# A change to a kernel

A Trainium2 kernel in raw Bass. Each change is traced through the code before it is run; then its result is given, and at the end why.

## The inputs

The reference program's inputs, by name, type and shape:

~~~text
x: float32 [6250, 256]
src: int32 [100000]
dst: int32 [100000]
edge_attr_4: float32 [100000, 4]
edge_attr_8: float32 [100000, 8]
node_vec1: float32 [6250, 1]
L0_gnn_W_gc: float32 [256, 256]
L0_gnn_b_gc: float32 [256]
L0_gnn_W_res: float32 [256, 256]
L0_gnn_b_res: float32 [256]
L0_gnn_Wg: float32 [256, 64]
L0_gnn_bg: float32 [64]
L0_gnn_w1: float32 [64, 256, 512]
L0_gnn_b1: float32 [64, 512]
L0_gnn_w2: float32 [64, 512, 256]
L0_gnn_b2: float32 [64, 256]
L0_gnn_gamma: float32 [256]
L0_gnn_beta: float32 [256]
L1_gnn_w_neigh: float32 [256, 256]
L1_gnn_w_self: float32 [256, 256]
L1_gnn_b_self: float32 [256]
L2_gnn_W_conv: float32 [256, 128]
L2_gnn_b_conv: float32 [128]
L2_gnn_W_lin: float32 [128, 256]
L2_gnn_b_lin: float32 [256]
L3_gnn_sc_w0: float32 [64, 64]
L3_gnn_sc_w1: float32 [64, 64]
L3_gnn_lin1_w0: float32 [64, 64]
L3_gnn_lin1_w1: float32 [64, 64]
L3_gnn_fc_w1: float32 [8, 64]
L3_gnn_fc_w2: float32 [64, 256]
L3_gnn_lin2_w00: float32 [64, 64]
L3_gnn_lin2_w01: float32 [64, 64]
L3_gnn_lin2_w10: float32 [64, 64]
L3_gnn_lin2_w11: float32 [64, 64]
~~~

## The kernel

This version passes the check below. Parts that the changes do not touch are left out, as marked.

~~~python
from contextlib import ExitStack
import numpy as np
import concourse.bass as bass
from concourse import mybir
F32 = mybir.dt.float32
I32 = mybir.dt.int32
U32 = mybir.dt.uint32
BF16 = mybir.dt.bfloat16
ALU = mybir.AluOpType
ACT = mybir.ActivationFunctionType
AX_X = mybir.AxisListType.X
ds = bass.ds
N = 6250
E = 100000
D = 256
P = 125
T = N // P
Q = 128
# ... lines 19 to 24 stand in the diff
CAP = 1024
MT = -(-((2 * N + X_EXP * (Q - 1)) // Q) // 6) * 6
TOK_ROWS = MT * Q
# ... lines 28 to 34 stand in the diff
    def __call__(self, ins):
        self.n += 1
        ins.then_inc(self.sem, 1)
        self.eng.wait_ge(self.sem, self.base + self.n)
def for_tiles(eng, count, body, ahead=(), ring=2):
    def step(t, b, first, last_b):
        for lead, f in ahead:
            if last_b is None or last_b + lead < ring:
                f(t + lead, (b + lead) % ring, first and b + lead < ring)
        body(t, b, first)
# ... lines 45 to 51 left out
    if count > 2 * ring:
        with eng.Fori(1, count // ring - 1) as i:
            for b in range(ring):
                step(ring * i + b, b, False, None)
    for b in range(ring):
# ... lines 57 to 62 stand in the diff
    def __init__(self, nc, ctx, a):
        self.nc, self.a = nc, a
        def sb(name, shape, dt=F32):
            return ctx.enter_context(nc.sbuf_tensor(name, shape, dt))
        self.x = sb("x_res", [P, T, D])
        self.acc_full = sb("acc", [Q, T * 2 * D])
        self.acc = self.acc_full[0:P, :]
        self.src_w = sb("src_w", [Q, 2 * WINDOWS], I32)
        self.dst_w = sb("dst_w", [Q, 2 * WINDOWS])
# ... lines 72 to 78 stand in the diff
        self.deg_in = sb("deg_in", [P, T])
        self.ra = sb("ra", [P, T])
        self.rb = sb("rb", [P, T])
        self.rc = sb("rc", [P, T])
        self.stats = sb("stats", [P, T, 6])
        self.mv = sb("mv", [P, T, 2])
        self.rstd = sb("rstd", [P, T])
        self.nmr = sb("nmr", [P, T])
        self.eps = sb("eps", [Q, 1])
        self.bank = [ctx.enter_context(nc.psum_tensor(f"bank{i}", [Q, 512], F32)) for i in range(8)]
# ... lines 89 to 91 left out
    def phase(self, name):
        return Phase(self, name)
class Phase:
    def __init__(self, net, name):
        self.net, self.nc, self.name = net, net.nc, name
# ... lines 97 to 105 left out
    def sb(self, name, shape, dt=F32):
        return self.ctx.enter_context(self.nc.sbuf_tensor(f"{self.name}_{name}", shape, dt))
    def sem(self, name):
        sem = self.nc.alloc_semaphore(f"{self.name}_{name}")
        self.net.used.append(sem)
        return sem
    def block(self):
        return self.nc.Block()
# ... lines 114 to 120 left out
def split_node(step, dve, ids, tile, lane, whole):
# ... lines 122 to 124 left out
    step(dve.scalar_tensor_tensor(lane, tile, -float(P), lane, ALU.mult, ALU.add))
    low = whole.bitcast(F32)
    step(dve.tensor_scalar(low, lane, 0.0, None, ALU.is_lt))
    step(dve.tensor_tensor(tile, tile, low, ALU.subtract))
    step(dve.scalar_tensor_tensor(lane, low, float(P), lane, ALU.mult, ALU.add))
    step(dve.tensor_scalar(low, lane, float(P), None, ALU.is_ge))
    step(dve.tensor_tensor(tile, tile, low, ALU.add))
    step(dve.scalar_tensor_tensor(lane, low, -float(P), lane, ALU.mult, ALU.add))
def prepare(net):
    nc, a = net.nc, net.a
    COLS = 8
# ... lines 136 to 162 stand in the diff
                pool.memset(net.ones[:, :], 1.0).then_inc(s_const, 1)
# ... lines 164 to 212 stand in the diff
                                         ALU.mult, ALU.add).then_inc(s_pairs, 1)
# ... lines 214 to 258 stand in the diff
        s_own, s_own2 = ph.sem("own"), ph.sem("own2")
        with ph.block() as block:
            @block.vector
            def _(dve):
                with dve.Fori(0, T) as t:
# ... lines 264 to 269 left out
                dve.wait_ge(s_root, 1)
# ... lines 271 to 275 left out
            def _(act):
                act.wait_ge(s_var, T)
                act.activation(net.rstd[:, :], net.mv[:, :, 1], ACT.Sqrt, bias=net.eps[0:P, :]).then_inc(s_root, 1)
                factors(None, None, act, s_own, s_own2)
def node_row(view, t):
    return view[:, ds(t, 1), :].rearrange("p a d -> p (a d)")
def write_table(net, tag, table, scale, bias):
    with net.phase(tag) as ph:
        row = [ph.sb(f"row{b}", [P, D]) for b in (0, 1)]
        s_row, s_out = ph.sem("row"), [ph.sem("out0"), ph.sem("out1")]
        with ph.block() as block:
            @block.scalar
            def _(act):
                def body(t, b, first):
                    if not first:
                        act.wait_ge(s_out[b], (t - b) * 8)
                    act.activation(row[b][:, :], node_row(net.x, t), ACT.Relu, bias=bias[:, ds(t, 1)],
                                   scale=scale[:, ds(t, 1)]).then_inc(s_row, 1)
                for_tiles(act, T, body)
            @block.sync
            def _(sp):
                def body(t, b, first):
                    sp.wait_ge(s_row, t + 1)
                    sp.dma_start(table[ds(P * t, P), :], row[b][:, :]).then_inc(s_out[b], 16)
                for_tiles(sp, T, body)
                for b in (0, 1):
# ... lines 302 to 307 stand in the diff
    LEAD = 2
    with net.phase(tag) as ph:
        msg = [ph.sb(f"msg{r}", [Q, width]) for r in range(SLOTS)]
        hot = [ph.sb(f"hot{r}", [Q, P]) for r in range(SLOTS)]
        idx = [ph.sb(f"idx{g}", [Q, 4], I32) for g in range(GROUPS)]
        s_idx, s_idle = ph.sem("idx"), ph.sem("idle")
        s_msg = [ph.sem(f"msg{r}") for r in range(SLOTS)]
        s_hot, s_sum, s_add, s_clear = ph.sem("hot"), ph.sem("sum"), ph.sem("add"), ph.sem("clear")
        if clear is not None:
            zero, s_zero, s_filled = ph.sb("zero", [Q, 6 * D]), ph.sem("zero"), ph.sem("filled")
        with ph.block() as block:
            @block.gpsimd
            def _(pool):
                with pool.Fori(0, STEPS) as i:
                    for g in range(GROUPS):
                        pool.wait_ge(s_idx, GROUPS * i + g + 1)
                        carry_wait(pool, s_idle)
                        for r in range(4 * g, 4 * g + 4):
                            pool.indirect_dma_start(
                                out=msg[r][:, :], out_offset=None, in_=table[:, :],
                                in_offset=bass.IndirectOffsetOnAxis(ap=idx[g][:, r % 4:r % 4 + 1], axis=0),
                            ).then_inc(s_msg[r], 16)
            @block.vector
            def _(dve):
                def stage(i, g):
                    dve.wait_ge(s_sum, WPI * i + 2 * g + 2)
                    dve.tensor_copy(idx[g][:, :].bitcast(F32),
                                    net.src_w[:, ds(2 * WPI * i + 4 * g, 4)].bitcast(F32)).then_inc(s_idx, 1)
                    for r in range(4 * g, 4 * g + 4):
                        dve.tensor_scalar(hot[r][:, :], net.iota_i[:, 0:P],
                                          net.dst_w[:, ds(2 * WPI * i + r, 1)], None,
                                          ALU.is_equal).then_inc(s_hot, 1)
                def add(i, w):
                    tile = dve.value_load(net.win_tab[0:1, ds(WPI * i + w, 1)], min_val=0, max_val=T - 1)
# ... lines 342 to 347 stand in the diff
                        add(i, 2 * g)
                        add(i, 2 * g + 1)
                        if g + LEAD < GROUPS:
                            stage(i, g + LEAD)
                        elif not last:
                            stage(i + 1, g + LEAD - GROUPS)
                dve.memset(net.acc[:, 0:T * width], 0.0).then_inc(s_clear, 1)
# ... lines 355 to 358 left out
                with dve.Fori(0, STEPS - 1) as i:
# ... lines 360 to 362 left out
            def _(pe):
                pe.sem_inc(s_sum, WPI)
                with pe.Fori(0, STEPS) as i:
                    for w in range(WPI):
                        for r in (2 * w, 2 * w + 1):
# ... lines 368 to 374 stand in the diff
                def _(act):
                    act.activation(zero[:, :], net.iota_i[:, 0:1].broadcast_to([Q, 6 * D]), ACT.Copy,
                                   scale=0.0).then_inc(s_zero, 1)
                @block.sync
                def _(sp):
                    sp.wait_ge(s_zero, 1)
                    with sp.Fori(0, MT // 6) as g:
                        sp.dma_start(clear[ds(6 * Q * g, 6 * Q), :].rearrange("(p r) d -> p (r d)", p=Q),
                                     zero[:, :]).then_inc(s_filled, 16)
                    sp.wait_ge(s_filled, 16 * (MT // 6))
def node_stage(net, tag, chunks, load, stage, products, finish, steps=0, store=None):
    with net.phase(tag) as ph:
        rows = [ph.sb(f"rows{b}", [P, chunks * Q]) for b in (0, 1)]
        cols = [ph.sb(f"cols{b}", [Q, chunks, P]) for b in (0, 1)]
        turned, product = net.bank[0:2], net.bank[2:4]
        s_w, s_staged, s_turned, s_copied = ph.sem("w"), ph.sem("staged"), ph.sem("turned"), ph.sem("copied")
        s_product, s_finished, s_step = ph.sem("product"), ph.sem("finished"), ph.sem("step")
# ... lines 392 to 394 left out
        with ph.block() as block:
            @block.sync
            def _(sp):
                load(sp, ph, s_w)
                if store:
                    def body(t, b, first):
                        sp.wait_ge(s_finished, t + 1)
                        store(sp, t, b).then_inc(s_stored[b], 16)
                    for_tiles(sp, T, body)
                    for b in (0, 1):
                        sp.wait_ge(s_stored[b], 16 * (T // 2))
            @block.scalar
            def _(act):
                def body(t, b, first):
                    if not first:
                        act.wait_ge(s_turned, t - 1)
                    stage(act, t, rows[b]).then_inc(s_staged, 1)
                for_tiles(act, T, body)
            @block.tensor
            def _(pe):
                def turn(t, b, first):
                    pe.wait_ge(s_staged, t + 1)
                    for c in range(chunks):
                        mm = pe.transpose(turned[b][:, c * P:(c + 1) * P], rows[b][:, c * Q:(c + 1) * Q],
# ... lines 419 to 449 left out
        for name, _, pairs in items:
# ... lines 451 to 460 left out
def experts(net, buf, outb, exp_row):
    nc, a = net.nc, net.a
    xm = net.acc_view(D)
    with ExitStack() as ctx:
        def sb(name, shape, dt=F32):
            return ctx.enter_context(nc.sbuf_tensor(f"moe_{name}", shape, dt))
# ... lines 467 to 502 left out
            past, tiles_bc, start = ph.sb("past", [X_EXP, MT]), ph.sb("tiles_bc", [X_EXP, P]), ph.sb("start", [P, X_EXP])
# ... lines 504 to 507 left out
                                                       ph.sem("end"), ph.sem("past"))
            s_rows, s_diff, s_exp, s_zero = ph.sem("rows"), ph.sem("diff"), ph.sem("exp"), ph.sem("zero")
# ... lines 510 to 530 left out
                def _(act):
                    act.wait_ge(s_diff, 1)
                    act.activation(gate[:, :, 1], diff[:, :], ACT.Exp).then_inc(s_exp, 1)
# ... lines 534 to 582 left out
            s_row, s_to, s_sent = ph.sem("row"), ph.sem("to"), [ph.sem("sent0"), ph.sem("sent1")]
            with ph.block() as block:
                @block.scalar
                def _(act):
                    def body(t, b, first):
                        if not first:
                            act.wait_ge(s_sent[b], (t - b) * 16)
                        act.activation(row[b][:, :], node_row(xm, t), ACT.Copy).then_inc(s_row, 1)
                    for_tiles(act, T, body)
                @block.vector
                def _(dve):
                    def body(t, b, first):
                        if not first:
                            dve.wait_ge(s_sent[b], (t - b) * 16)
                        dve.tensor_copy(to[b][:, :].bitcast(F32), node_row(put, t).bitcast(F32)).then_inc(s_to, 1)
                    for_tiles(dve, T, body)
# ... lines 599 to 612 left out
        with net.phase("ffn") as ph:
            R = RING = 6
            KD, KH = D // Q, HID // Q
# ... lines 616 to 628 left out
            s_turned, s_copied, s_hidden, s_gelu = ph.sem("turned"), ph.sem("copied"), ph.sem("hidden"), ph.sem("gelu")
            s_product, s_res, s_stored = ph.sem("product"), ph.sem("res"), [ph.sem("st0"), ph.sem("st1")]
# ... lines 631 to 644 left out
                def _(pool):
                    def body(t, b, first):
                        e = pool.value_load(exp_tab[0:1, ds(t, 1)], min_val=0, max_val=X_EXP - 1)
                        r = b % R
                        if not (first and b < R):
                            pool.wait_ge(s_res, t - R + 1)
                        pool.dma_start(rows[r][:, :], buf[ds(Q * t, Q), :]).then_inc(s_in[r], 16)
                        pool.dma_start(b1[r][:, :], a["L0_gnn_b1"][ds(e, 1)].rearrange("e (p c) -> p (e c)", c=KH)).then_inc(s_in[r], 16)
                        pool.dma_start(b2[r][:, :], a["L0_gnn_b2"][ds(e, 1)].broadcast_to([Q, D])).then_inc(s_in[r], 16)
                    for_tiles(pool, MT, body, ring=RING)
# ... lines 655 to 716 left out
        with net.phase("take") as ph:
            R = 2
# ... lines 719 to 721 left out
            s_of, s_got, s_y, s_step = ph.sem("of"), [ph.sem("got0"), ph.sem("got1")], ph.sem("y"), ph.sem("step")
            with ph.block() as block:
                @block.gpsimd
                def _(pool):
                    def body(t, b, first):
                        pool.wait_ge(s_of, t + 1)
                        carry_wait(pool, s_idle)
                        for k in (0, 1):
                            pool.indirect_dma_start(
                                out=got[b][k][:, :], out_offset=None, in_=outb[:, :],
                                in_offset=bass.IndirectOffsetOnAxis(ap=of[b][:, k:k + 1], axis=0),
                            ).then_inc(s_got[b], 16)
                    for_tiles(pool, T, body)
# ... lines 735 to 756 left out
        s_w, s_part, s_all, s_step, s_yc, s_sq = (ph.sem("w"), ph.sem("part"), ph.sem("all"), ph.sem("step"),
                                                  ph.sem("yc"), ph.sem("sq"))
        s_var, s_root = ph.sem("var"), ph.sem("root")
# ... lines 760 to 762 left out
            def _(sp):
                sp.dma_start(gamma[:, :], row_of(a["L0_gnn_gamma"])).then_inc(s_w, 16)
                sp.dma_start(beta[:, :], row_of(a["L0_gnn_beta"])).then_inc(s_w, 16)
            @block.tensor
            def _(pe):
                for k in (0, 1):
                    pe.wait_ge(s_part, k + 1)
                    pe.matmul(net.bank[k][0:P, 0:D], net.ones[0:P, 0:P], part[:, :], start=True, stop=True).then_inc(s_all, 1)
            @block.scalar
            def _(act):
                act.wait_ge(s_yc, 1)
                act.activation(sq, y, ACT.Square).then_inc(s_sq, 1)
                act.wait_ge(s_var, 1)
                act.activation(scale[:, :], scale[:, :], ACT.Sqrt).then_inc(s_root, 1)
# ... lines 777 to 795 left out
def tensor_product_edges(net, table):
    nc, a = net.nc, net.a
    acc = net.acc_view(2 * D)
    R = 8
    HALVES = 2 * WINDOWS
    with net.phase("tp") as ph:
        attr = [ph.sb(f"attr{w}", [Q, 2, 4]) for w in range(R // 2)]
        scal = [ph.sb(f"scal{w}", [8, WIN]) for w in range(R // 2)]
        fc1, fc2 = ph.sb("fc1", [8, MUL]), ph.sb("fc2", [MUL, 4, MUL])
        hid = [ph.sb(f"hid{w}", [MUL, WIN]) for w in (0, 1)]
        src = [ph.sb(f"src{r}", [Q, D]) for r in range(R)]
        idx = [ph.sb(f"idx{w}", [Q, 2], I32) for w in range(R // 2)]
        hot = [ph.sb(f"hot{r}", [Q, P]) for r in range(R)]
        hots = [ph.sb(f"hots{r}", [Q, 4, P]) for r in (0, 1)]
        msg = [ph.sb(f"msg{r}", [Q, BL, MUL]) for r in (0, 1)]
        s_fc, s_fcs, s_attr = ph.sem("fc"), ph.sem("fcs"), [ph.sem(f"attr{w}") for w in range(R // 2)]
        s_idx, s_src, s_idle = ph.sem("idx"), [ph.sem(f"src{r}") for r in range(R)], ph.sem("idle")
        s_z, s_hid, s_w = ph.sem("z"), ph.sem("hid"), ph.sem("w")
        s_hot, s_hots, s_msg, s_half, s_add = ph.sem("hot"), ph.sem("hots"), ph.sem("msg"), ph.sem("half"), ph.sem("add")
        s_zero = ph.sem("zero")
# ... lines 816 to 821 left out
        with ph.block() as block:
            @block.sync
            def _(sp):
                sp.dma_start(fc1[:, :], a["L3_gnn_fc_w1"][:, :]).then_inc(s_fc, 16)
                for k, of in enumerate(fc2_of):
                    sp.dma_start(fc2[:, k, :], a["L3_gnn_fc_w2"][:, of * MUL:(of + 1) * MUL]).then_inc(s_fc, 16)
                def body(h, b, first):
                    if b % 2:
                        return
                    w = b // 2
                    e0 = sp.value_load(net.win_tab[0:1, ds(WINDOWS + window(h, b), 1)], min_val=0, max_val=E)
# ... lines 833 to 840 stand in the diff
                def body(h, b, first):
                    if b % 2 == 0:
                        pool.wait_ge(s_idx, h + 2)
                        carry_wait(pool, s_idle)
                    pool.indirect_dma_start(
                        out=src[b][:, :], out_offset=None, in_=table[:, :],
                        in_offset=bass.IndirectOffsetOnAxis(ap=idx[b // 2][:, b % 2:b % 2 + 1], axis=0)).then_inc(s_src[b], 16)
                for_tiles(pool, HALVES, body, ring=R)
            @block.scalar
            def _(act):
                def hidden(h, b, first):
# ... lines 852 to 857 left out
                    act.activation(hid[w][:, :], zb[w][0:MUL, 0:WIN], ACT.Silu, scale=8 ** -0.5).then_inc(s_hid, 2)
                def body(h, b, first):
                    act.wait_ge(s_hot, h + 1)
                    act.wait_ge(s_attr[b // 2], 4 * (h - b) + 32)
# ... lines 862 to 869 left out
            def _(pe):
                def first_product(h, b, first):
# ... lines 872 to 874 left out
                    pe.wait_ge(s_attr[w], 4 * (h - b) + 32)
# ... lines 876 to 885 left out
                def body(h, b, first):
# ... lines 887 to 895 left out
                    for c in range(3):
                        mm = pe.matmul(out[:, 4 + c:8:3 - c, :], hots[j][:, 1 + c, :], m[:, 4:6 + c:1 + c, :],
# ... lines 898 to 903 left out
            def _(dve):
                dve.memset(net.acc[:, :], 0.0).then_inc(s_zero, 1)
                dve.wait_ge(s_fc, 16 * 5)
                dve.tensor_scalar(fc2[:, 0:3, :], fc2[:, 0:3, :], 1.679 * MUL ** -0.5, None, ALU.mult).then_inc(s_fcs, 1)
                dve.tensor_scalar(fc2[:, 3, :], fc2[:, 3, :], 1.679 * MUL ** -0.5 * 3 ** -0.5, None, ALU.mult).then_inc(s_fcs, 1)
                def stage(h, b, first):
                    if b % 2 == 0:
                        if not fresh(first, b, R):
                            dve.wait_ge(s_half, h - R + 2)
                        dve.tensor_copy(idx[b // 2][:, :].bitcast(F32),
                                        net.src_w[:, ds(h, 2)].bitcast(F32)).then_inc(s_idx, 2)
                    dve.tensor_scalar(hot[b][:, :], net.iota_i[:, 0:P], net.dst_w[:, ds(h, 1)], None,
                                      ALU.is_equal).then_inc(s_hot, 1)
# ... lines 917 to 923 left out
                def body(h, b, first):
# ... lines 925 to 931 left out
                    sv = src[b][:, :].rearrange("p (b n) -> p b n", n=MUL)
                    dve.tensor_tensor(m[:, 0:8:4, :], wv[:, 0:2, :], sv[:, 0:1, :].broadcast_to([Q, 2, MUL]), ALU.mult)
                    quad = m.rearrange("p (g k) n -> p g k n", g=2)[:, :, 1:4, :]
                    dve.tensor_tensor(quad, bc(wv[:, 2:4, :], 2, [Q, 2, 3, MUL]),
                                      bc(sv[:, 1:4, :], 1, [Q, 2, 3, MUL]), ALU.mult).then_inc(s_msg, 1)
                    if j == 0 and not fresh(first, b, 2):
                        add(h - 2, window(h, b) - 1, (b // 2 + 1) % 2, fresh(first, b, 4))
# ... lines 939 to 946 stand in the diff
        table0, table1 = dram(nc, "table0", [N, D]), dram(nc, "table1", [N, D])
# ... lines 948 to 953 stand in the diff
                                  scale=net.rstd[:, ds(t, 1)])
        def four_products(pe, cols, po):
            for c in range(4):
                mm = pe.matmul(po[0:P, 0:D], cols[:, c, :], net.got["w"][:, c, :], start=(c == 0), stop=(c == 3))
# ... lines 958 to 976 stand in the diff
        def finish0(dve, step, t, b, po):
            row = node_row(acc256, t)
            step(dve.tensor_tensor(row, po[0:P, 0:D], net.got["b1"][:, :], ALU.add))
            return dve.tensor_tensor(row, row, net.got["b2"][:, :], ALU.add)
# ... lines 981 to 1002 left out
        def factors2(step, dve, act, s1, s2):
            if act:
                act.wait_ge(s2, 1)
                act.activation(net.ra[:, :], net.ra[:, :], ACT.Sqrt).then_inc(s1, 1)
            else:
                dve.tensor_scalar(net.ra[:, :], net.deg_in[:, :], 1.0, None, ALU.add).then_inc(s2, 1)
                dve.wait_ge(s1, 1)
                step(dve.reciprocal(net.ra[:, :], net.ra[:, :]))
        layer_stats(net, "ln2", factors2)
        with ExitStack() as c2:
# ... lines 1013 to 1015 left out
            def products2(pe, cols, po):
                for c in (0, 1):
                    mm = pe.matmul(po[0:P, 0:half], cols[:, c, :], net.got["w"][:, c, :], start=(c == 0), stop=(c == 1))
# ... lines 1019 to 1048 left out
        with ExitStack() as c3:
# ... lines 1050 to 1056 left out
            def products3(pe, cols, po):
                w = net.got["w"]
                for c in (0, 1):
                    pe.matmul(po[0:P, c * Q:(c + 1) * Q], cols[:, c, :], w[:, c, :], start=(c == 0), stop=True,
                              skip_group_check=True)
                    mm = pe.matmul(po[0:P, D + c * Q:D + (c + 1) * Q], cols[:, c, :], w[:, 2 + c, :], start=False,
# ... lines 1063 to 1077 left out
        with ExitStack() as c4:
            row4 = [c4.enter_context(nc.sbuf_tensor(f"row4_{b}", [P, D], F32)) for b in (0, 1)]
            def stage4(act, t, rows):
                of = node_row(acc512, t).rearrange("p (b u) -> p b u", u=MUL)
                to = rows[:, :].rearrange("p (b u) -> p b u", u=MUL)
# ... lines 1083 to 1086 left out
            def products4(pe, cols, po):
                w = net.got["w"]
                for c in range(4):
                    mm = pe.matmul(po[0:P, c * MUL:(c + 1) * MUL], cols[:, c, :], w[:, min(c, 1), :], start=(c == 0),
                                   stop=True, skip_group_check=True)
                return mm
            def finish4(dve, step, t, b, po):
                xr = node_row(net.x, t)
                sc = net.rc[:, ds(t, 1)]
                dve.scalar_tensor_tensor(row4[b][:, 0:MUL], po[0:P, 0:MUL], sc, xr[:, 0:MUL], ALU.mult, ALU.add)
                return dve.scalar_tensor_tensor(row4[b][:, MUL:D].rearrange(parts, c=3),
                                                po[0:P, MUL:D].rearrange("p (c u) -> p c u", c=3), sc,
                                                xr[:, MUL:D].rearrange(parts, c=3), ALU.mult, ALU.add)
            def store4(sp, t, b):
                return sp.dma_start(out[ds(P * t, P), :], row4[b][:, :])
            node_stage(net, "node4", 4, loader(("w", [Q, 2, MUL], lambda w: [
# ... lines 1103 to 1108 stand in the diff
        s_w, s_step = ph.sem("w"), ph.sem("step")
        with ph.block() as block:
            @block.sync
            def _(sp):
                sp.dma_start(b_conv[:, :], row_of(net.a["L2_gnn_b_conv"])).then_inc(s_w, 16)
            @block.vector
            def _(dve):
                step = Chain(dve, s_step)
                wide = [P, T, half]
                step(dve.tensor_tensor(acc, acc, own, ALU.add))
                step(dve.tensor_tensor(acc, acc, bc(net.ra[:, :], 2, wide), ALU.mult))
                dve.wait_ge(s_w, 16)
                step(dve.tensor_tensor(acc, acc, bc(b_conv[:, :], 1, wide), ALU.add))
def load_node_attr(net):
    with net.phase("attr") as ph:
        s_w, s_t = ph.sem("w"), ph.sem("t")
        rows = ph.sb("rows", [T, P])
        with ph.block() as block:
            @block.sync
            def _(sp):
                sp.dma_start(rows[:, :], net.a["node_vec1"].rearrange("(t p) k -> t (p k)", p=P)).then_inc(s_w, 16)
            @block.tensor
            def _(pe):
                pe.wait_ge(s_w, 16)
                pe.transpose(net.bank[0][0:P, 0:T], rows[:, :], net.ident[0:T, 0:T]).then_inc(s_t, 1)
            @block.vector
            def _(dve):
                dve.wait_ge(s_t, 1)
                dve.tensor_copy(net.rc[:, :], net.bank[0][0:P, 0:T])
_OUT_SHAPE = (N, D)
def kernel(**inputs):
    import concourse.bacc as _bacc
    from concourse.bass_utils import run_bass_kernel_spmd as _run
    src, dst = np.asarray(inputs["src"]), np.asarray(inputs["dst"])
    arrays = {}
    edge_index = np.full((E + WIN, 2), -1, np.int32)
# ... lines 1145 to 1169 left out
~~~

## The check

Each version is built for the chip and then run in the instruction-level simulator with its race detector on. The run must end, and the outputs must be finite and agree with the reference within bounds. A version can fail by a data race, a semaphore race, a deadlock, NaN or inf, wrong values, a read of memory that it has not written, or a refusal by the build. The simulator fills memory that was never written with NaN and refuses most reads of bytes that still belong to an earlier tile.

## Change 1, to the kernel above

~~~diff
--- before.py
+++ after.py
@@ -19,6 +19,8 @@
 WIN = 2 * Q
 WPI = 8
 WINDOWS = -(-((E + T * (WIN - 1)) // WIN) // WPI) * WPI
+GROUPS_W = 4
+WG = WINDOWS // GROUPS_W
 EC = E // P
 X_EXP = 64
 HID = 512
@@ -28,7 +30,7 @@
 MUL = 64
 LN_EPS = 1e-5
 BN_EPS = 1e-5
-assert N == P * T and E == P * EC and T % 2 == 0
+assert N == P * T and E == P * EC and T % 2 == 0 and WINDOWS == WG * GROUPS_W and WG <= Q
 class Chain:
     def __init__(self, eng, sem, base=0):
         self.eng, self.sem, self.base, self.n = eng, sem, base, 0
@@ -57,6 +59,8 @@
         step(count - ring + b, b, False, b)
 def carry_wait(eng, sem):
     eng.sem_inc(sem, 1)
+def dram(nc, name, shape, dt=F32):
+    return nc.dram_tensor(name, shape, dt, kind="Internal").ap()
 def bc(ap, axis, shape):
     return ap.unsqueeze(axis).broadcast_to(shape)
 class Net:
@@ -72,7 +76,13 @@
         self.win_tab = sb("win_tab", [1, 2 * WINDOWS], I32)
         self.ident = sb("ident", [Q, Q])
         self.iota_i = sb("iota_i", [Q, WINDOWS])
-        self.part_i = sb("part_i", [Q, 2])
+        self.first_edge = sb("first_edge", [WG, GROUPS_W], I32)
+        self.base_col = sb("base_col", [WG, GROUPS_W])
+        self.below = sb("below", [P, T])
+        self.flag = sb("flag", [1, 1], I32)
+        self.edges = dram(nc, "edges", [E + WIN, 2], I32)
+        self.attr = dram(nc, "attr", [E + WIN, 4])
+        self.scal_t = dram(nc, "scal_t", [8, E + WIN])
         self.ones = sb("ones", [Q, Q])
         self.tri = sb("tri", [Q, Q])
         self.deg_out = sb("deg_out", [P, T])
@@ -136,27 +146,29 @@
     with net.phase("prep") as ph:
         base = net.acc
         ids = [base[:, k * EC:(k + 1) * EC].bitcast(I32) for k in (0, 1)]
-        tiles = [base[:, (2 + k) * EC:(3 + k) * EC] for k in (0, 1)]
-        lanes = [base[:, (4 + k) * EC:(5 + k) * EC] for k in (0, 1)]
-        whole = [base[:, (6 + k) * EC:(7 + k) * EC].bitcast(I32) for k in (0, 1)]
+        next_dst = base[:, 2 * EC:3 * EC].bitcast(I32)
+        tiles, lanes = base[:, 3 * EC:4 * EC], base[:, 4 * EC:5 * EC]
+        whole = base[:, 5 * EC:6 * EC].bitcast(I32)
+        dst_f, next_f = base[:, 6 * EC:7 * EC], base[:, 7 * EC:8 * EC]
+        junk = base[:, 8 * EC:9 * EC]
+        tiles_bf, lanes_bf = ph.sb("tiles_bf", [P, EC], BF16), ph.sb("lanes_bf", [P, EC], BF16)
+        iota_bf = ph.sb("iota_bf", [P, P], BF16)
         lane_hot = [ph.sb(f"lane_hot{k}", [P, COLS, P], BF16) for k in (0, 1)]
         tile_hot = [ph.sb(f"tile_hot{k}", [P, COLS, T], BF16) for k in (0, 1)]
         zero_bf = ph.sb("zero_bf", [P, P], BF16)
+        bounds = ph.sb("bounds", [P, T])
+        below, count = net.below, ph.sb("count", [P, T])
+        bad = ph.sb("bad", [P, 1])
         col = ph.sb("col", [T, 8])
         coli = ph.sb("coli", [T, 1], I32)
         past = ph.sb("past", [T, WINDOWS])
-        base_row = ph.sb("base_row", [Q, WINDOWS])
-        erow = ph.sb("erow", [1, WINDOWS])
-        edges_w = ph.sb("edges_w", [Q, 4 * WINDOWS], I32)
+        first_col = ph.sb("first_col", [WG, GROUPS_W])
+        number = ph.sb("number", [WG, GROUPS_W])
         s_const, s_x, s_ids = ph.sem("const"), ph.sem("x"), [ph.sem("src"), ph.sem("dst")]
         s_step, s_hot, s_used, s_hist = ph.sem("step"), ph.sem("hot"), ph.sem("used"), ph.sem("hist")
-        s_deg, s_cnt, s_pairs, s_end = ph.sem("deg"), ph.sem("cnt"), ph.sem("pairs"), ph.sem("end")
-        s_past, s_sum, s_tab, s_win = ph.sem("past"), ph.sem("sum"), ph.sem("tab"), ph.sem("win")
-        s_win2, s_zero = ph.sem("win2"), ph.sem("zero")
-        hist = net.bank[0:2]
-        tile_h, first_h, base_h = net.bank[2], net.bank[3], net.bank[4]
-        small = net.bank[5]
-        edge_rows = a["edge_index"]
+        s_below, s_cnt, s_pairs, s_end = ph.sem("below"), ph.sem("cnt"), ph.sem("pairs"), ph.sem("end")
+        s_past, s_sum, s_copies, s_zero = ph.sem("past"), ph.sem("sum"), ph.sem("copies"), ph.sem("zero")
+        hist, tile_h, first_h, small, by_window = net.bank[0], net.bank[2], net.bank[3], net.bank[5], net.bank[4]
         with ph.block() as block:
             @block.gpsimd
             def _(pool):
@@ -164,49 +176,52 @@
                 pool.memset(net.eps[:, :], LN_EPS).then_inc(s_const, 1)
                 pool.iota(net.iota_i[:, :], [[1, WINDOWS]], base=0, channel_multiplier=0,
                           allow_small_or_imprecise_dtypes=True).then_inc(s_const, 1)
-                pool.iota(net.part_i[:, :], [[0, 2]], base=0, channel_multiplier=1,
+                pool.iota(number[:, :], [[WIN * WG, GROUPS_W]], base=0, channel_multiplier=WIN,
                           allow_small_or_imprecise_dtypes=True).then_inc(s_const, 1)
                 pool.wait_ge(s_const, 4)
                 pool.affine_select(out=net.ident[:, :], in_=net.ones[:, :], compare_op=ALU.is_equal, fill=0.0,
                                    base=0, pattern=[[-1, Q]], channel_multiplier=1).then_inc(s_const, 1)
                 pool.affine_select(out=net.tri[:, :], in_=net.ones[:, :], compare_op=ALU.is_ge, fill=0.0,
                                    base=-1, pattern=[[1, Q]], channel_multiplier=-1).then_inc(s_const, 1)
-            def load_windows(eng, first, count, sem):
-                eng.wait_ge(s_tab, 2)
-                with eng.Fori(first, first + count) as w:
-                    e0 = eng.value_load(net.win_tab[0:1, ds(WINDOWS + w, 1)], min_val=0, max_val=E)
-                    eng.dma_start(edges_w[:, ds(4 * w, 4)],
-                                  edge_rows[ds(e0, WIN), :].rearrange("(p j) w -> p (j w)", j=2)).then_inc(sem, 16)
             @block.sync
             def _(sp):
-                for k, name in enumerate(("src", "dst")):
-                    sp.dma_start(ids[k], a[name].rearrange("(p c) -> p c", c=EC)).then_inc(s_ids[k], 16)
-                xv = a["x"].rearrange("(t p) d -> p t d", p=P)
-                sp.dma_start(net.x[:, :, :], xv).then_inc(s_x, 16)
-                load_windows(sp, 0, WINDOWS // 2, s_win)
+                dst, tail = a["dst"], (P - 1) * EC
+                sp.dma_start(ids[1], dst.rearrange("(p c) -> p c", c=EC)).then_inc(s_ids[1], 16)
+                sp.dma_start(next_dst[0:P - 1, :],
+                             dst[1:tail + 1].rearrange("(p c) -> p c", c=EC)).then_inc(s_ids[1], 16)
+                sp.dma_start(next_dst[P - 1:P, 0:EC - 1], dst[tail + 1:E].unsqueeze(0)).then_inc(s_ids[1], 16)
+                sp.dma_start(next_dst[P - 1:P, EC - 1:EC], dst[E - 1:E].unsqueeze(0)).then_inc(s_ids[1], 16)
+                sp.dma_start(ids[0], a["src"].rearrange("(p c) -> p c", c=EC)).then_inc(s_ids[0], 16)
+                sp.dma_start(net.x[:, :, :], a["x"].rearrange("(t p) d -> p t d", p=P)).then_inc(s_x, 16)
                 sp.wait_ge(s_x, 16)
             @block.scalar
             def _(act):
-                load_windows(act, WINDOWS // 2, WINDOWS // 2, s_win2)
+                for to, of, rows in ((net.edges, a["edge_index"], 208), (net.attr, a["edge_attr"], 416)):
+                    act.dma_start(to.rearrange("(r n) k -> r (n k)", r=rows),
+                                  of.rearrange("(r n) k -> r (n k)", r=rows)).then_inc(s_copies, 16)
+                act.dma_start(net.scal_t.rearrange("k (r n) -> (k r) n", r=32),
+                              a["edge_scal_t"].rearrange("k (r n) -> (k r) n", r=32)).then_inc(s_copies, 16)
+                act.wait_ge(s_copies, 48)
             @block.vector
             def _(dve):
                 step = Chain(dve, s_step)
                 dve.memset(zero_bf[:, :], 0.0).then_inc(s_zero, 1)
                 dve.wait_ge(s_const, 6)
-                for k in (0, 1):
-                    dve.wait_ge(s_ids[k], 16)
-                    split_node(step, dve, ids[k], tiles[k], lanes[k], whole[k])
-                with dve.Fori(0, EC // COLS) as g:
-                    for k in (0, 1):
-                        dve.wait_ge(s_used, 2 * g + 1 + k)
-                        dve.tensor_tensor(lane_hot[k][:, :, :], bc(lanes[k][:, ds(COLS * g, COLS)], 2, [P, COLS, P]),
-                                          bc(net.iota_i[0:P, 0:P], 1, [P, COLS, P]), ALU.is_equal).then_inc(s_hot, 1)
-                        dve.tensor_tensor(tile_hot[k][:, :, :], bc(tiles[k][:, ds(COLS * g, COLS)], 2, [P, COLS, T]),
-                                          bc(net.iota_i[0:P, 0:T], 1, [P, COLS, T]), ALU.is_equal).then_inc(s_hot, 1)
-                dve.wait_ge(s_hist, 2)
-                dve.tensor_scalar(net.deg_out[:, :], hist[0][0:P, 0:T], 1.0, None, ALU.max)
-                dve.tensor_copy(net.deg_in[:, :], hist[1][0:P, 0:T]).then_inc(s_deg, 1)
-                dve.wait_ge(s_cnt, 1)
+                dve.tensor_copy(iota_bf[:, :], net.iota_i[0:P, 0:P])
+                step(dve.tensor_scalar(bounds[:, :], net.iota_i[0:P, 0:T], float(P), float(P), ALU.mult, ALU.add))
+                dve.wait_ge(s_ids[1], 64)
+                dve.tensor_copy(next_f, next_dst)
+                step(dve.tensor_copy(dst_f, ids[1]))
+                for b in range(T):
+                    dve.tensor_scalar(junk, dst_f, bounds[:, b:b + 1], 0.0, ALU.is_lt, ALU.add,
+                                      accum_out=below[:, b:b + 1]).then_inc(s_below, 1)
+                dve.wait_ge(s_below, T)
+                dve.tensor_copy(count[:, 0:1], below[:, 0:1])
+                dve.tensor_tensor(count[:, 1:T], below[:, 1:T], below[:, 0:T - 1], ALU.subtract)
+                step(dve.tensor_tensor(junk, dst_f, next_f, ALU.is_gt))
+                dve.tensor_reduce(bad[:, :], junk, AX_X, ALU.add).then_inc(s_below, 1)
+                dve.wait_ge(s_cnt, 2)
+                dve.tensor_copy(net.flag[:, :], small[0:1, 2:3])
                 step(dve.tensor_copy(col[:, 0:1], small[0:T, 0:1]))
                 ceil_div(step, dve, col[:, 1:2], col[:, 0:1], WIN, coli[:, :], col[:, 2:3])
                 dve.scalar_tensor_tensor(col[:, 3:4], col[:, 1:2], -float(WIN), col[:, 0:1],
@@ -214,45 +229,92 @@
                 dve.wait_ge(s_end, 1)
                 step(dve.tensor_tensor(col[:, 4:5], small[0:T, 1:2], col[:, 1:2], ALU.add))
                 dve.tensor_scalar(past[:, :], net.iota_i[0:T, :], col[:, 4:5], None, ALU.is_ge).then_inc(s_past, 1)
-                dve.wait_ge(s_sum, 3)
-                dve.tensor_scalar(net.win_tab[0:1, 0:WINDOWS], tile_h[0:1, 0:WINDOWS], float(T - 1), None,
-                                  ALU.min).then_inc(s_tab, 1)
-                step(dve.scalar_tensor_tensor(erow[:, :], net.iota_i[0:1, :], float(WIN), first_h[0:1, 0:WINDOWS],
-                                              ALU.mult, ALU.add))
-                dve.tensor_scalar(net.win_tab[0:1, WINDOWS:2 * WINDOWS], erow[:, :], float(E), None,
-                                  ALU.min).then_inc(s_tab, 1)
-                step(dve.tensor_scalar(base_row[:, :], base_h[:, 0:WINDOWS], float(T - 1), float(P),
-                                       ALU.min, ALU.mult))
-                dve.wait_ge(s_win, 16 * (WINDOWS // 2))
-                dve.wait_ge(s_win2, 16 * (WINDOWS // 2))
-                got = edges_w[:, :].rearrange("p (w j k) -> p w j k", j=2, k=2)
-                dve.tensor_copy(net.src_w[:, :].rearrange("p (w j) -> p w j", j=2), got[:, :, :, 0])
-                dve.tensor_tensor(net.dst_w[:, :].rearrange("p (w j) -> p w j", j=2), got[:, :, :, 1],
-                                  bc(base_row[:, :], 2, [Q, WINDOWS, 2]), ALU.subtract)
+                dve.wait_ge(s_sum, 2 + 2 * GROUPS_W)
+                dve.tensor_scalar(net.win_tab[0:1, 0:WINDOWS], tile_h[0:1, 0:WINDOWS], float(T - 1), None, ALU.min)
+                step(dve.scalar_tensor_tensor(junk[0:1, 0:WINDOWS], net.iota_i[0:1, :], float(WIN),
+                                              first_h[0:1, 0:WINDOWS], ALU.mult, ALU.add))
+                dve.tensor_scalar(net.win_tab[0:1, WINDOWS:2 * WINDOWS], junk[0:1, 0:WINDOWS], float(E), None, ALU.min)
+                step(dve.tensor_tensor(first_col[:, :], number[:, :], by_window[0:WG, 0:GROUPS_W], ALU.add))
+                dve.tensor_scalar(net.first_edge[:, :], first_col[:, :], float(E), None, ALU.min)
+                dve.tensor_scalar(net.base_col[:, :], by_window[0:WG, GROUPS_W:2 * GROUPS_W], float(T - 1), float(P),
+                                  ALU.min, ALU.mult)
+                dve.wait_ge(s_ids[0], 16)
+                split_node(step, dve, ids[0], tiles, lanes, whole)
+                dve.tensor_copy(tiles_bf[:, :], tiles)
+                step(dve.tensor_copy(lanes_bf[:, :], lanes))
+                with dve.Fori(0, EC // COLS // 2) as g:
+                    for k in (0, 1):
+                        dve.wait_ge(s_used, 2 * g + 1 + k)
+                        cols = ds(COLS * (2 * g + k), COLS)
+                        dve.tensor_tensor(lane_hot[k][:, :, :], bc(lanes_bf[:, cols], 2, [P, COLS, P]),
+                                          bc(iota_bf[:, :], 1, [P, COLS, P]), ALU.is_equal).then_inc(s_hot, 1)
+                        dve.tensor_tensor(tile_hot[k][:, :, :], bc(tiles_bf[:, cols], 2, [P, COLS, T]),
+                                          bc(iota_bf[:, 0:T], 1, [P, COLS, T]), ALU.is_equal).then_inc(s_hot, 1)
+                dve.wait_ge(s_hist, 1)
+                dve.tensor_scalar(net.deg_out[:, :], hist[0:P, 0:T], 1.0, None, ALU.max)
+                dve.memset(net.deg_in[:, :], 0.0)
             @block.tensor
             def _(pe):
-                pe.wait_ge(s_zero, 1)
-                for k in (0, 1):
-                    pe.matmul(hist[k][0:P, 0:T], zero_bf[:, :], zero_bf[:, 0:T], start=True, stop=False,
-                              skip_group_check=True).then_inc(s_used, 1)
-                with pe.Fori(0, EC // COLS) as g:
-                    for k in (0, 1):
-                        pe.wait_ge(s_hot, 4 * g + 2 + 2 * k)
-                        for j in range(COLS):
-                            mm = pe.matmul(hist[k][0:P, 0:T], lane_hot[k][:, j, :], tile_hot[k][:, j, :],
-                                           start=False, stop=False, skip_group_check=True)
-                        mm.then_inc(s_used, 1)
-                for k in (0, 1):
-                    pe.matmul(hist[k][0:P, 0:T], zero_bf[:, :], zero_bf[:, 0:T], start=False, stop=True,
-                              skip_group_check=True).then_inc(s_hist, 1)
-                pe.wait_ge(s_deg, 1)
-                pe.matmul(small[0:T, 0:1], net.deg_in[:, :], net.ones[0:P, 0:1], start=True, stop=True).then_inc(s_cnt, 1)
+                pe.wait_ge(s_const, 6)
+                pe.wait_ge(s_below, T + 1)
+                pe.matmul(small[0:T, 0:1], count[:, :], net.ones[0:P, 0:1], start=True, stop=True).then_inc(s_cnt, 1)
+                pe.matmul(small[0:1, 2:3], bad[:, :], net.ones[0:P, 0:1], start=True, stop=True).then_inc(s_cnt, 1)
                 pe.wait_ge(s_pairs, 1)
                 pe.matmul(small[0:T, 1:2], net.tri[0:T, 0:T], col[:, 1:2], start=True, stop=True).then_inc(s_end, 1)
                 pe.wait_ge(s_past, 1)
                 pe.matmul(tile_h[0:1, 0:WINDOWS], net.ones[0:T, 0:1], past[:, :], start=True, stop=True).then_inc(s_sum, 1)
                 pe.matmul(first_h[0:1, 0:WINDOWS], col[:, 3:4], past[:, :], start=True, stop=True).then_inc(s_sum, 1)
-                pe.matmul(base_h[:, 0:WINDOWS], net.ones[0:T, :], past[:, :], start=True, stop=True).then_inc(s_sum, 1)
+                for g in range(GROUPS_W):
+                    of = past[:, WG * g:WG * (g + 1)]
+                    pe.matmul(by_window[0:WG, g:g + 1], of, col[:, 3:4], start=True, stop=True).then_inc(s_sum, 1)
+                    pe.matmul(by_window[0:WG, GROUPS_W + g:GROUPS_W + g + 1], of, net.ones[0:T, 0:1],
+                              start=True, stop=True).then_inc(s_sum, 1)
+                pe.wait_ge(s_zero, 1)
+                pe.matmul(hist[0:P, 0:T], zero_bf[:, :], zero_bf[:, 0:T], start=True, stop=False,
+                          skip_group_check=True).then_inc(s_used, 2)
+                with pe.Fori(0, EC // COLS // 2) as g:
+                    for k in (0, 1):
+                        pe.wait_ge(s_hot, 4 * g + 2 + 2 * k)
+                        for j in range(COLS):
+                            mm = pe.matmul(hist[0:P, 0:T], lane_hot[k][:, j, :], tile_hot[k][:, j, :],
+                                           start=False, stop=False, skip_group_check=True)
+                        mm.then_inc(s_used, 1)
+                pe.matmul(hist[0:P, 0:T], zero_bf[:, :], zero_bf[:, 0:T], start=False, stop=True,
+                          skip_group_check=True).then_inc(s_hist, 1)
+def load_windows(net):
+    with net.phase("windows") as ph:
+        got = [ph.sb(f"got{g}", [WG, 2 * WIN], I32) for g in range(GROUPS_W)]
+        src = [ph.sb(f"src{g}", [WG, WIN]) for g in range(GROUPS_W)]
+        dst = [ph.sb(f"dst{g}", [WG, WIN]) for g in range(GROUPS_W)]
+        s_got, s_flat, s_turned = ph.sem("got"), ph.sem("flat"), ph.sem("turned")
+        of_src, of_dst = net.bank[0:2], net.bank[2:4]
+        runs = bass.AP(net.edges.tensor, net.edges.offset, [[2, E + 1], [1, 2 * WIN]])
+        with ph.block() as block:
+            @block.gpsimd
+            def _(pool):
+                for g in range(GROUPS_W):
+                    pool.indirect_dma_start(
+                        out=got[g][:, :], out_offset=None, in_=runs,
+                        in_offset=bass.IndirectOffsetOnAxis(ap=net.first_edge[:, g:g + 1], axis=0)).then_inc(s_got, 16)
+            @block.vector
+            def _(dve):
+                dve.wait_ge(s_got, 16 * GROUPS_W)
+                for g in range(GROUPS_W):
+                    dve.tensor_copy(src[g][:, :], got[g][:, 0::2]).then_inc(s_flat, 1)
+                    dve.tensor_scalar(dst[g][:, :], got[g][:, 1::2], net.base_col[:, g:g + 1], None,
+                                      ALU.subtract).then_inc(s_flat, 1)
+                dve.wait_ge(s_turned, 4 * GROUPS_W)
+                for j in (0, 1):
+                    dve.tensor_copy(net.src_w[:, j::2], of_src[j][:, 0:WINDOWS])
+                    dve.tensor_copy(net.dst_w[:, j::2], of_dst[j][:, 0:WINDOWS])
+            @block.tensor
+            def _(pe):
+                for g in range(GROUPS_W):
+                    pe.wait_ge(s_flat, 2 * g + 2)
+                    for j in (0, 1):
+                        for of, to in ((src[g], of_src[j]), (dst[g], of_dst[j])):
+                            pe.transpose(to[:, WG * g:WG * (g + 1)], of[:, j::2],
+                                         net.ident[0:WG, 0:WG]).then_inc(s_turned, 1)
 def layer_stats(net, tag, factors):
     with net.phase(tag) as ph:
         s_stat, s_step, s_var, s_root = ph.sem("stat"), ph.sem("step"), ph.sem("var"), ph.sem("root")
@@ -302,6 +364,7 @@
                     sp.wait_ge(s_out[b], 16 * (T // 2))
 def aggregate(net, tag, table, width, clear=None):
     acc = net.acc_view(width)
+    degrees = clear is not None
     SLOTS = 2 * WPI
     GROUPS = WPI // 2
     STEPS = WINDOWS // WPI
@@ -342,6 +405,9 @@
                     dve.wait_ge(s_sum, WPI * i + w + 1 + WPI)
                     dve.wait_ge(s_add, WPI * i + w + 1)
                     row = node_row(acc, tile)
+                    if degrees:
+                        degree = net.deg_in[:, ds(tile, 1)]
+                        dve.tensor_tensor(degree, degree, net.bank[w][0:P, width:width + 1], ALU.add)
                     dve.tensor_tensor(row, row, net.bank[w][0:P, 0:width], ALU.add).then_inc(s_add, 1)
                 def steps(i, last):
                     for g in range(GROUPS):
@@ -368,7 +434,11 @@
                             pe.wait_ge(s_hot, SLOTS * i + r + 1)
                             pe.wait_ge(s_msg[r], 16 * i + 16)
                             mm = pe.matmul(net.bank[w][0:P, 0:width], hot[r][:, :], msg[r][:, :],
-                                           start=(r % 2 == 0), stop=(r % 2 == 1))
+                                           start=(r % 2 == 0), stop=(r % 2 == 1 and not degrees),
+                                           skip_group_check=degrees)
+                            if degrees:
+                                mm = pe.matmul(net.bank[w][0:P, width:width + 1], hot[r][:, :], net.ones[:, 0:1],
+                                               start=False, stop=(r % 2 == 1), skip_group_check=True)
                         mm.then_inc(s_sum, 1)
             if clear is not None:
                 @block.scalar
@@ -833,8 +903,8 @@
                     if not fresh(first, b, R):
                         sp.wait_ge(s_half, h - R + 2)
                     sp.dma_start(attr[w][:, :, :].rearrange("p j k -> p (j k)"),
-                                 a["edge_attr"][ds(e0, WIN), :].rearrange("(p j) k -> p (j k)", j=2)).then_inc(s_attr[w], 16)
-                    sp.dma_start(scal[w][:, :], a["edge_scal_t"][:, ds(e0, WIN)]).then_inc(s_attr[w], 16)
+                                 net.attr[ds(e0, WIN), :].rearrange("(p j) k -> p (j k)", j=2)).then_inc(s_attr[w], 16)
+                    sp.dma_start(scal[w][:, :], net.scal_t[:, ds(e0, WIN)]).then_inc(s_attr[w], 16)
                 for_tiles(sp, HALVES, body, ring=R)
             @block.gpsimd
             def _(pool):
@@ -939,8 +1009,6 @@
                 dve.wait_ge(s_zero, 1)
                 for_tiles(dve, HALVES, body, ahead=((4, stage),), ring=R)
                 add(2 * WINDOWS - 2, WINDOWS - 1, (WINDOWS - 1) % 2, False)
-def dram(nc, name, shape, dt=F32):
-    return nc.dram_tensor(name, shape, dt, kind="Internal").ap()
 def gnn_kernel(nc, a, out):
     with ExitStack() as ctx:
         net = Net(nc, ctx, a)
@@ -948,6 +1016,7 @@
         table2, table3 = dram(nc, "table2", [N, D // 2]), dram(nc, "table3", [N, D])
         buf, outb = dram(nc, "token_rows", [TOK_ROWS, D]), dram(nc, "expert_rows", [TOK_ROWS, D])
         prepare(net)
+        load_windows(net)
         acc256, acc128, acc512 = net.acc_view(D), net.acc_view(D // 2), net.acc_view(2 * D)
         def relu_norm(act, t, rows):
             return act.activation(rows, node_row(net.x, t), ACT.Relu, bias=net.nmr[:, ds(t, 1)],
@@ -958,19 +1027,16 @@
             return mm
         def factors0(step, dve, act, s1, s2):
             if act:
-                act.activation(net.ra[:, :], net.deg_out[:, :], ACT.Sqrt).then_inc(s1, 1)
-                act.wait_ge(s2, 1)
-                act.activation(net.rb[:, :], net.rb[:, :], ACT.Sqrt).then_inc(s1, 1)
+                act.activation(net.rb[:, :], net.deg_out[:, :], ACT.Sqrt).then_inc(s1, 1)
             else:
-                dve.tensor_scalar(net.rb[:, :], net.deg_in[:, :], 1.0, None, ALU.max).then_inc(s2, 1)
-                dve.wait_ge(s1, 2)
-                step(dve.reciprocal(net.ra[:, :], net.ra[:, :]))
+                dve.wait_ge(s1, 1)
                 step(dve.reciprocal(net.rb[:, :], net.rb[:, :]))
-                step(dve.tensor_tensor(net.rc[:, :], net.ra[:, :], net.nmr[:, :], ALU.mult))
-                step(dve.tensor_tensor(net.ra[:, :], net.ra[:, :], net.rstd[:, :], ALU.mult))
+                step(dve.tensor_tensor(net.rc[:, :], net.rb[:, :], net.nmr[:, :], ALU.mult))
+                step(dve.tensor_tensor(net.ra[:, :], net.rb[:, :], net.rstd[:, :], ALU.mult))
         layer_stats(net, "ln0", factors0)
         write_table(net, "tab0", table0, net.ra, net.rc)
         aggregate(net, "agg0", table0, D, clear=buf)
+        root_of_degree(net)
         def stage0(act, t, rows):
             act.activation(rows[:, 0:D], node_row(acc256, t), ACT.Copy, scale=net.rb[:, ds(t, 1)])
             return relu_norm(act, t, rows[:, D:2 * D])
@@ -1103,6 +1169,19 @@
                 (w[MUL * h:MUL * (h + 1), k, :], a["L3_gnn_lin2_w" + n][:, :])
                 for k, h, n in ((0, 0, "00"), (0, 1, "01"), (1, 0, "10"), (1, 1, "11"))])),
                 stage4, products4, finish4, steps=0, store=store4)
+def root_of_degree(net):
+    with net.phase("root") as ph:
+        s_clip, s_root, s_step = ph.sem("clip"), ph.sem("root"), ph.sem("step")
+        with ph.block() as block:
+            @block.vector
+            def _(dve):
+                dve.tensor_scalar(net.rb[:, :], net.deg_in[:, :], 1.0, None, ALU.max).then_inc(s_clip, 1)
+                dve.wait_ge(s_root, 1)
+                dve.reciprocal(net.rb[:, :], net.rb[:, :]).then_inc(s_step, 1)
+            @block.scalar
+            def _(act):
+                act.wait_ge(s_clip, 1)
+                act.activation(net.rb[:, :], net.rb[:, :], ACT.Sqrt).then_inc(s_root, 1)
 def scale_and_bias(net, acc, own, b_conv):
     half = D // 2
     with net.phase("gcn") as ph:
~~~

### Trace

1. The hunks in order.
 - Constants: `GROUPS_W = 4`, `WG`, an assert.
 - `dram` moves up in the file, ahead of `Net`.
 - Net: `part_i` goes; `first_edge`, `base_col`, `below`, `flag` and DRAM `edges`, `attr`, `scal_t` come.
 - `prepare`: new carving of `acc`, bf16 copies, counts from sorted `dst`, bank 4 `by_window`, one histogram in bank 0, DRAM copies on ACT.
 - `load_windows`: gathers, then transposes into banks 0 to 3.
 - `aggregate`: a degree column at `width` of each bank, added into `deg_in`.
 - Tensor product: reads `net.attr`, `net.scal_t`.
 - `factors0` shrinks; `root_of_degree` is new.

2. Sizes. 100000 + 50*255 = 112750; //256 gives 440, a multiple of 8, so WINDOWS = 440 and WG = 110. The assert holds. Nine slices of EC = 800 use 7200 of `acc`'s 25600 columns. `load_windows` adds 4*(2048+1024+1024) = 16384 bytes in a phase. The large residents are `acc` 102400 and `x_res` 51200, with about 17 KB of visible small tables, so that phase stays well below 208 KiB.

3. DRAM copies. E + WIN = 100256 = 208*482 = 416*241 = 32*3133. For `scal_t`, k steps 100256 = 32*3133, so `(k r)` merges. Three increments of 16 meet `act.wait_ge(s_copies, 48)`, which ends that stream before the block closes. The gather and the later attribute loads sit in later blocks.

4. The `dst` loads. tail = 99200; `dst[1:tail + 1]` has 99200 = 124*800 values, the next 799, the last 1. Four DMAs share one semaphore and DVE waits for all 64, so mixed partial completions cannot satisfy it early. `ids[0]` has its own semaphore, waited at 16.

5. Constants. Pool increments: ones, eps, iota, number make 4, then two selects make 6. `number[p,g]` = 28160*g + 256*p = 256*(110g+p), exact in fp32. Both DVE and PE wait for 6.

6. Counting. `bounds[b]` = 125(b+1). Fifty accumulating instructions raise `s_below` to 50, and DVE waits T before reading `below`. The two `count` writes precede the chained compare and `tensor_reduce(bad...)`, which raises it to 51. PE waits `T + 1`; VectorE is strict FIFO, so `count` is complete too. Could `junk` be read stale? The compare into it is a `step`, which waits.

7. Bank 5. Two matmuls write columns 0 and 2, raising `s_cnt` to 2. DVE reads both, then `s_pairs` lets PE write column 1. Each group is a single matmul, so clearing bits costs nothing. The column 0 read is a `step`, and the flag read precedes it. No concurrent access remains.

8. Bank 4. `of` is [50, 110], the right side [50, 1], the output [110, 1]. Two earlier matmuls plus 8 make 10 = `2 + 2 * GROUPS_W`. All eight columns are written before DVE reads. `first_edge` = min(256w + offset, 100000), matching `win_tab`'s second half; `base_col` = min(tile, 49)*125.

9. Histogram. The initial matmul gives `s_used` 2. Trip g=0 waits 1 and 2; g=1, k=0 waits 3, met when chunk 0 finishes; g=25, k=1 waits 52, met by chunk 49, which used the same buffer; g=49, k=1 waits 100, met by chunk 97. PE waits 4g+2+2k: 2, 4, ... up to 200, the DVE total. 50*2*8 = 800 columns are covered. Values up to 124 are exact in bf16, and sums stay in fp32 PSUM. `tiles_bf` is followed by a chained `lanes_bf`; `iota_bf` by many chained steps. DVE waits `s_hist` before reading bank 0.

10. Is there a cycle between the engines? DVE reaches `s_sum` after issuing `past`; PE does the ten matmuls before waiting for `s_hot`. DVE then builds the hot tiles. None.

11. The gather. `runs` has E+1 rows stepping 2 elements, each 512 long. Index 100000 ends at 200000+512 = 200512 = 2*100256, exactly in bounds. Would an index be scaled by 2, the row step (also the row width of the `edges` tensor), or by the view's 512? Scaled by 512 it would read wrong rows. The printed lines do not show how the builder picks the factor, and the Trainium skill does not say. The stated step is 2, and that reading gives the wanted runs; the doubt remains.

12. Turning. `s_flat` reaches 2g+2 after group g, the value PE waits for. PE makes 4 transposes a group, 16 in total, equal to `4 * GROUPS_W`. Input [110,128] stepped by 2 becomes [128,110] at columns 110g, last 330:440, below 512. Edge 2p+j of window w lands in `src_w[p, 2w+j]`, the former layout. DVE reads the banks only after 16. The outputs are fp32 in PSUM and the integers are small; those for `src_w` are then cast to int32 on the SBUF write. Pads give -1 minus base, never a lane.

13. The degree column. Does its missing `start` leave garbage? For r even, the 256-column matmul has `start=True`, which clears the bits of the entire 2 KiB bank in quadrants 0 to 3 (M=125). The degree matmul at column 256 finds its bit clear and overwrites. For r odd both accumulate. The PSUM page of the Trainium skill describes this idiom: disjoint columns, `first_mm` only on the first matmul. `mm` is rebound, so `s_sum` rises on the degree matmul, last in order.

14. DVE side. `degree` reads column 256 before `row`, and the `s_hot` increments of a later `stage`, which free the bank for PE, come after both. Consecutive windows of one tile read and write the same `deg_in` column; `dve.wait_ge(s_add, WPI * i + w + 1)` waits for the previous `row`, issued after the previous `degree` on a FIFO engine. `deg_in` was zeroed in `prepare`, and no printed line reads it before the aggregate. The `s_hot` wait by which PE waits for a free bank is unchanged.

15. Factors. ACT takes the root of `deg_out` into `rb`, DVE waits 1, inverts, and forms `rc` and `ra`, as `write_table` expects. `root_of_degree` clips, roots and inverts `deg_in` with both cross waits; a block end precedes `stage0`'s read of `rb`. `s2` unused blocks nobody in `factors0`.

16. Names. `part_i`'s only visible uses were in `prepare`; other uses would be in left-out lines. The argument order of `tensor_reduce` cannot be confirmed from the printed lines.

17. Weighing. No certain fault was found. The riskiest access is the gather through `runs`: its bounds close with `[[2, E + 1], [1, 2 * WIN]]` against E+WIN rows, while its scaling is undecided. The degree column closes with `start=(r % 2 == 0)` ahead of it. The forecast is a pass; should it fail, wrong rows from the gather or a refusal of the view would be the likely cause.

Verdict before the run: it passes the check (chance of passing: 80 in 100).

### Result

The version was refused by the build.

~~~text
AssertionError: indirect_dma_start: the indexed AP [[2, 100001], [1, 512]] (in_ when in_offset is given, out when out_offset is given) must be contiguous. The chip reads each indexed row at base + index * (product of the sizes after the offset axis) and ignores the AP's strides. Index a contiguous view instead, for example flatten the tensor and multiply the indices by the real row stride.
  line 1246, in kernel: gnn_kernel(nc, a, out)
  line 1019, in gnn_kernel: load_windows(net)
  line 293, in load_windows: @block.gpsimd
  line 296, in _: pool.indirect_dma_start(
~~~

## Trying a fix

Step 11 raised this doubt; `[[2, 100001], [1, 512]]` is its `runs`. The message settles it: an index is scaled by 512, the stride 2 ignored. Repair needs a contiguous view whose row product is 2. `net.edges[:, :]` supplies that, keeping `first_edge` unscaled; each `got` row still takes 512 values.

~~~diff
--- before.py
+++ after.py
@@ -289,5 +289,5 @@
         s_got, s_flat, s_turned = ph.sem("got"), ph.sem("flat"), ph.sem("turned")
         of_src, of_dst = net.bank[0:2], net.bank[2:4]
-        runs = bass.AP(net.edges.tensor, net.edges.offset, [[2, E + 1], [1, 2 * WIN]])
+        runs = net.edges[:, :]
         with ph.block() as block:
             @block.gpsimd
~~~

The view is contiguous and its row product is 2, so index e starts at element 2e; e = 100000 plus 512 elements ends exactly at 200512. The new risk is the length of a run: it must come from the 512-wide `got[g]`, not from the two-wide source row, or the build refuses or most of `got` stays unwritten. Faults after this line may also have been hidden. A pass is more likely than not. Chance of passing: 72 in 100.

The patched version failed with a data race.

~~~text
RaceCondition: Single-core race (core 0)
WRITE(acc) without proper synchronization with prior op WRITE(acc) which is DVE instruction #6, but this WRITE is only synchronized with DVE instructions through #5.
Prior Instruction I-85 : DVE TensorScalarPtr wait:S[prep_step]>=2 out=[dt.float32@acc_set+6400:[[25600, 125], [1, 800]], dt.float32@below_set:[[50, 125], [1, 1]]] in=[dt.float32@acc_set+4800:[[25600, 125], [1, 800]], dt.float32@prep_bounds_set:[[50, 125], [1, 1]], 0] op0=AluOpType.is_lt reverse0=False op1=AluOpType.add reverse1=False apply_transpose=False is_tensor_scalar_addr=False is_scalar_tensor_tensor=False is_tensor_tensor_scan=False negate_second_output=False  update:S[prep_below]++1
[cut]
~~~

### A second try, on top of the first

The first cause was right: the build no longer refuses the view, and the simulator now shows a fault that the refusal hid. The printed prior instruction is DVE #6, the comparison for b = 0: memset, `iota_bf`, `bounds`, `next_f` and `dst_f` are #1 to #5. It writes 800 values of `junk` at acc offset 6400 = 8 * 800. The newer write is cut; the next comparison, b = 1, writes the same bytes, having waited only through #5. The change's `for b in range(T)` raises `s_below` every time but waits only after the loop. Each comparison must complete before the next rewrites `junk`. A wait for `b + 1` inside the loop supplies that, the last one being the old wait for T. Elsewhere in the printed code, rewrites of `junk` already follow waits.

~~~diff
--- before.py
+++ after.py
@@ -216,5 +216,5 @@
                     dve.tensor_scalar(junk, dst_f, bounds[:, b:b + 1], 0.0, ALU.is_lt, ALU.add,
                                       accum_out=below[:, b:b + 1]).then_inc(s_below, 1)
-                dve.wait_ge(s_below, T)
+                    dve.wait_ge(s_below, b + 1)
                 dve.tensor_copy(count[:, 0:1], below[:, 0:1])
                 dve.tensor_tensor(count[:, 1:T], below[:, 1:T], below[:, 0:T - 1], ALU.subtract)
~~~

Comparison b raises `s_below` to b + 1 and the wait holds the next until then, so all fifty rewrites of `junk` are ordered. The final wait is for 50, and `bad` still raises the count to 51 for PE. No memory or semaphore is added and no cycle arises. The gather's run length passed the build but has not been shown by a run, and the degree column is also untried; both leave some risk. Chance of passing: 77 in 100.

The patched version passed the check.

The passing run confirms both patches: the contiguous view gives the right rows with `first_edge` unscaled and `got` setting the run length, and the wait for `b + 1` orders the rewrites of `junk`. That wait cures the fault for the check. The comparisons' element results in `junk` are never read, and the later compare into `junk` follows the wait for all fifty, so the race could change no output through `junk`; the wait is there for the check's ordering rule. The first try's "Repair needs" was too narrow: the message also allows a flattened view with the indices multiplied by the real row stride. The degree column passed with the rest, tested by no run alone, and the patched version was not run on a chip.

## Why change 1 failed

The rule comes from the build's message: the chip scales an index by the row size of the indexed view, whatever step was written. Before the change, windows came by a plain `dma_start` at `ds(e0, WIN)`, so no indirect DMA scaled an index to find them.

The second rule is the race detector's: a VectorE instruction that rewrites bytes must be ordered by a wait or an explicit drain after the earlier write has completed, even on one engine. The former `prepare` had no shared `junk`.

On a chip. The build refuses this version, so no program exists and nothing reaches a chip.

The trace in hindsight. Step 11 reached the right place and asked the right question. It then settled for "The stated step is 2, and that reading gives the wanted runs", which assumes that an indexed AP's stride is honoured. The pattern already showed overlapping rows, and the safe form was at hand: every other gather in the printed lines passes a plain view such as `table[:, :]`, whose row step equals its row width. Step 17 named a refusal of the view only as a fallback.

Step 6 asked only whether `junk` could be read stale. It did not ask about the fifty `tensor_scalar` instructions that all write `junk` with no wait between them. The build's refusal hid that race, and the first patched run showed it. The patched version waits on `s_below` after each of them. Recounted, the semaphore values of steps 8, 9 and 12 hold.

To carry over. When a change gives an indirect DMA a hand-built AP, check that the AP is contiguous, and so that the indexed axis's step equals the product of the sizes after it. If it is not, as in overlapping windows, index a contiguous view whose row size is the wanted scale and let the other operand set the run length, or flatten the tensor and multiply the indices by the real row stride. Look also at outputs that nobody reads: a VectorE loop that rewrites one needs a wait or an explicit drain between the writes, or separate bytes for each write.
